# Gated convolution, linear attention and routed experts on image pairs

A Trainium2 kernel in raw Bass, and a series of changes to it. Each change is traced through the code, then its result is given.

The kernel takes 32 images as 16 pairs, with 64 channels of two images on 128 partitions and 1024 tokens along the free axis, two pairs (slots) per group and eight groups. `turns` pipelines the groups: while group `a` runs its dense stages (convolution, attention and four layer normalisations), the experts of the groups before it are computed and added into `XB`. TensorE writes the dense stages into `R[s]`, 1024 fp32 columns and so two PSUM banks per slot; ScalarE and VectorE read them out to `T1`, `T2`, `XN`, `U` and `XF`. For a layer normalisation, tokens are put on partitions, each run of 64 columns is squared, summed and scaled into `T1`, and `tokens` transposes `T1` back to channels on partitions. Every handover between engines is a counting semaphore, and `nth` turns a group, a slot and a half into the count to wait for.

## The inputs

The reference program's inputs, by name, type and shape:

~~~text
x: float32 [32, 64, 32, 32]
L0_conv_info_w: float32 [16, 64]
L0_conv_info_b: float32 [16]
L0_conv_mask_w: float32 [16, 64]
L0_conv_mask_b: float32 [16]
L0_conv_out_w: float32 [64, 256]
L0_conv_out_b: float32 [64]
L1_attn_Wq: float32 [64, 64]
L1_attn_Wk: float32 [64, 64]
L1_attn_Wv: float32 [64, 64]
L1_attn_Wm: float32 [64, 64]
L1_attn_W1: float32 [128, 128]
L1_attn_W2: float32 [128, 64]
L1_attn_g1: float32 [64]
L1_attn_b1: float32 [64]
L1_attn_g2: float32 [64]
L1_attn_b2: float32 [64]
L1_ffn_gate_w: float32 [64, 8]
L1_ffn_gate_b: float32 [8]
L1_ffn_W1: float32 [8, 64, 128]
L1_ffn_b1: float32 [8, 128]
L1_ffn_W2: float32 [8, 128, 64]
L1_ffn_b2: float32 [8, 64]
~~~

## The kernel

This version passes the check below. Parts that the changes do not touch are left out, as marked.

~~~python
from contextlib import ExitStack
import numpy as np
import concourse.bass as bass
from concourse import mybir
F32 = mybir.dt.float32
F32R = mybir.dt.float32r
I32 = mybir.dt.int32
ALU = mybir.AluOpType
ACT = mybir.ActivationFunctionType
AX_X = mybir.AxisListType.X
P = 128
C = 64
IMGS = 32
T = 1024
PAIRS = IMGS // 2
G = 2
GROUPS = PAIRS // G
CH = 512
NCH = T // CH
TB = T // P
IC = 16
E = 8
HD = 8
HID = 128
EP = E // 2
CH_UNITS = E * NCH
US = G * CH_UNITS
VW = P + 2
LN_EPS = 1e-5
ATT_EPS = 1e-6
LNS = 4
COLS = {}
# ... lines 33 to 40 left out
NW = _at
B_IM, B_OUT, G1, B1, G2, B2, B1E, B2E = 0, 1, 2, 3, 4, 5, 8, 16
NREP = 6
NSEL = 2 * EP
NORMS = 2 * TB
FAR = 1e30
HEADS = P // HD
RSQRT_GUESS = float(0x5F3759DF - 0x400000 - 0x80000000)
SCHEDULE = [
# ... lines 50 to 60 left out
CHAIN_STEPS = (1 + LNS) * 11
ROUTER_STEPS = 14
ROUTER = ("gates", "gate_exp", "choose_1", "choose_2", "gate_rows", "first_unit")
assert sum(n for _, n in SCHEDULE) == US
TAIL = sum(n for _, n in SCHEDULE[:[name for name, _ in SCHEDULE].index("first_unit")])
def build(nc, x, wpack, w1e, reps, out):
    xd = x.rearrange("(n two) c t -> n (two c) t", two=2)
    od = out.rearrange("(n two) c t -> n (two c) t", two=2)
    with ExitStack() as ctx:
        def sb(name, shape, dt=F32):
            return ctx.enter_context(nc.sbuf_tensor(name, shape, dt))
        def sem(name):
            return ctx.enter_context(nc.semaphore(name))
        def sems(name):
            return [sem(f"{name}{g}") for g in range(G)]
        W = sb("W", [P, NW])
        X = sb("X", [P, G, T])
        XB = sb("XB", [P, 2, G, T])
        XN = sb("XN", [P, G, T])
        T1 = sb("T1", [P, G, T])
        T2 = sb("T2", [P, G, T])
        BIG = sb("BIG", [P, G, 4, T])
        IM = sb("IM", [P, G, T], F32R)
        XF = sb("XF", [P, 2, G, T])
        CWB = sb("CWB", [P, G, E, T])
        RT = sb("RT", [P, G, 5 * P + NORMS])
        CWR = sb("CWR", [P, G, P])
        gates_hbm = nc.dram_tensor("gates_hbm", (G, 2 * E, T), F32).ap()
        KVM = sb("KVM", [P, G, P])
        KS = sb("KS", [P, G, HEADS])
        RZ = sb("RZ", [P, G, TB, HEADS])
        SM = sb("SM", [P, 4, G, NORMS])
        H = sb("H", [P, 2, 2, CH])
        TM = sb("TM", [P, 2, CH])
        WMC = sb("WMC", [P, P])
        W2C = sb("W2C", [P, C])
        W1G = sb("W1G", [P, HID])
        BH = sb("BH", [P, 1])
        BT = sb("BT", [P, 1])
        W1E = sb("W1E", [P, E, HID])
        B2S = sb("B2S", [P, 2, EP])
        REP = sb("REP", [P, NREP, P], F32R)
        ST = sb("ST", [P, G, 32])
        def psum(name, columns):
            return ctx.enter_context(nc.psum_tensor(name, [P, columns], F32))
        R = [psum(f"R{s}", T) for s in range(G)]
        HP = psum("HP", 2 * CH)
        YC = [psum(f"YC{k}", CH) for k in range(2)]
        def w(name, rows=slice(0, P)):
            a, n = COLS[name]
            return W[rows, a:a + n]
        def col(k, rows=slice(0, P)):
            a = COLS["cols"][0] + k
            return W[rows, a:a + 1]
        raw_reps = BIG[:, 0, 1:3, :].rearrange("p a t -> p (a t)")[:, 0:NREP * P]
        def half(c):
            return slice(c * CH, (c + 1) * CH)
        def token_blocks(c):
            return slice(c * TB // NCH, (c + 1) * TB // NCH)
        def img(k):
            return slice(k * C, (k + 1) * C)
        Q = [BIG[:, s, 0, :] for s in range(G)]
        K = [BIG[:, s, 1, :] for s in range(G)]
        V = [BIG[:, s, 2:4, :].rearrange("p a t -> p (a t)")[:, 0:TB * VW].rearrange("p (j c) -> p j c", c=VW)
             for s in range(G)]
        U = [[BIG[:, s, k, :] for k in range(2)] for s in range(G)]
        HA = [[BIG[:, s, 2 + k, :] for k in range(2)] for s in range(G)]
        w_in = sem("w_in")
        r_in = sem("r_in")
        e_in = sem("e_in")
        b_in = sem("b_in")
        act_prep = sem("act_prep")
        prep_pe = sem("prep_pe")
        prep_done = sem("prep_done")
        x_in = sems("x_in")
        gn_part = sem("gn_part")
        gn_stat = sem("gn_stat")
        gn_dev = sem("gn_dev")
        gn_avg = sem("gn_avg")
        gn_var = sem("gn_var")
        gn_done = sem("gn_done")
# ... lines 142 to 149 left out
        oc_act = sem("oc_act")
        x1_done = sem("x1_done")
        ln_ps = sem("ln_ps")
        ln_sq = sem("ln_sq")
        ln_stat = sem("ln_stat")
# ... lines 155 to 193 left out
        y_ps = sem("y_ps")
        comb_done = sem("comb_done")
        acc_done = sem("acc_done")
        out_done = sems("out_done")
        ones_set = sem("ones_set")
        dve_prep = sem("dve_prep")
        chain = sem("chain")
        router = sem("router")
        def pieces(slots):
            return [(s, c) for s in slots for c in range(NCH)]
        PIECES = pieces(range(G))
        def nth(n, s, c=None):
            if c is None:
                return (n - 1) * G + s + 1
            return ((n - 1) * G + s) * NCH + c + 1
        LAST = NCH - 1
        def unit(u):
            return u // CH_UNITS, u // NCH % E, u % NCH
        def gt(k):
            return RT[:, :, P * k:P * k + P]
        def rows(t):
            return t.rearrange("p g (r e) -> p g r e", e=E)
        def turn(a, b, c, par, parts):
            stages, started, left = {}, None, None
            if c is not None:
                ends, left = parts(None, c, 1 - par)
                stages["finish_1"] = ends.get("finish_1")
            if b is not None:
                ends, started = parts(None, b, par)
                stages["finish_0"] = ends.get("finish_0")
                routing, _ = parts(b, None, 1 - par)
                stages.update((name, routing.get(name)) for name in ROUTER)
            if a is not None:
                dense, _ = parts(a, None, par)
                stages.update((name, f) for name, f in dense.items()
                              if name not in ROUTER and not name.startswith("finish"))
            u = US - TAIL
            for name, units in SCHEDULE:
                if stages.get(name):
                    stages[name]()
                if name == "first_unit":
                    u, left = 0, started
                for _ in range(units if left else 0):
                    left(u)
                    u += 1
                if not left:
                    u += units
        def turns(eng, parts, apart=0):
            turn(0, None, None, 0, parts)
            turn(1, 0, None, 1, parts)
            with eng.Fori(0, GROUPS // 2 - 1 - apart) as i:
                turn(i * 2 + 2, i * 2 + 1, i * 2, 0, parts)
                turn(i * 2 + 3, i * 2 + 2, i * 2 + 1, 1, parts)
            for a in range(GROUPS - 2 * apart, GROUPS):
                turn(a, a - 1, a - 2, a % 2, parts)
            turn(None, GROUPS - 1, GROUPS - 2, 0, parts)
            turn(None, None, GROUPS - 1, 1, parts)
        def exists(g):
            return not isinstance(g, int) or 0 <= g < GROUPS
        def starting(a):
            return isinstance(a, int) and a == 0
        block = ctx.enter_context(nc.Block())
        @block.sync
        def _(sp):
# ... lines 258 to 263 left out
            for k in range(2):
                for q in range(2):
                    sp.dma_start(B2S[img(k), q, :], b2[img(q), :])\
                        .then_inc(b_in, 16)
            def parts(a, b, par):
                def attention_input():
                    for s in range(G):
                        sp.wait_ge(num_ps, nth(a + 1, s, LAST))
                        for k in range(2):
                            sp.dma_start(U[s][k][0:C, :], XN[img(k), s, :]).then_inc(u_in[s], 16)
                def next_input():
                    if isinstance(a, int) and a == GROUPS - 1:
                        return
                    for s in range(G):
                        sp.wait_ge(xs_done, nth(a + 1, s))
                        sp.dma_start(X[:, s, :], xd[a * G + G + s]).then_inc(x_in[s], 16)
                def gate_weights():
                    sp.wait_ge(cwt_done, a + 1)
                    for s in range(G):
                        sp.dma_start(gates_hbm[s].rearrange("r (j t) -> (r j) t", t=P), CWR[:, s, :]).then_inc(cw_out, 16)
                    sp.wait_ge(cw_out, (a + 1) * 16 * G)
                    spread(0)
                def spread(s):
                    for signal, experts in ((cw_first[s], slice(0, 2)), (cw_rest[s], slice(2, E))):
                        for k in range(2):
                            rows = gates_hbm[s, E * k:E * k + E, :][experts]
                            sp.dma_start(CWB[img(k), s, experts, :],
                                         rows.unsqueeze(0).broadcast_to([C, experts.stop - experts.start, T]))\
                                .then_inc(signal, 16)
                def last_weights():
                    if exists(a - 1):
                        sp.wait_ge(comb_done, a * US)
                    spread(1)
                def store(s):
                    sp.wait_ge(acc_done, b * US + (s + 1) * CH_UNITS)
                    sp.dma_start(od[b * G + s], XB[:, 1 - par, s, :]).then_inc(out_done[s], 16)
                return {"features_1": next_input, "message": attention_input, "gate_rows": gate_weights, "first_unit": last_weights, "finish_0": lambda: store(0),
                                  "finish_1": lambda: store(1)}, lambda u: None
# ... lines 302 to 305 left out
        def _(pe):
# ... lines 307 to 309 left out
            mm(YC[0][:, P:P + C], w("w2_t"), w("center")[:, 0:C], start=True, stop=True)
            mm(YC[0][:, P + C:P + C + 1], w("w1"), col(B1), start=True, stop=True).then_inc(prep_pe, 1)
            def parts(a, b, par):
                def group_stats():
                    for s in range(G):
                        pe.wait_ge(gn_stat, nth(a + 1, s))
                        if exists(a - 1):
                            pe.wait_ge(lg_done, nth(a, s))
                        mm(R[s][:, 0:2], w("pairavg"), ST[:, s, 12:14], start=True, stop=True).then_inc(gn_avg, 1)
                def info_mask(s):
                    pe.wait_ge(gn_done, nth(a + 1, s))
                    for c in range(NCH):
                        mm(R[s][img(c), half(c)], w("wim"), XN[:, s, half(c)], start=True, stop=True)\
                            .then_inc(im_ps, 1)
                def replicate(n):
                    if n == 0 and starting(a):
                        pe.wait_ge(prep_done, 1)
                        pe.wait_ge(act_prep, 2)
                    for s, c in PIECES:
                        if n == 0:
                            pe.wait_ge(hl_done, nth(a + 1, s, c))
                            if exists(a - 1):
                                pe.wait_ge(cwt_done, a)
                        elif n % 3 == 1:
                            pe.wait_ge(ir_done, nth(a * 2 + n // 3 + 1, s, c))
                        else:
                            pe.wait_ge(prod_done, nth(a * 4 + (n + 1) // 3 + n // 3, s, c))
                        mm(R[s][:, half(c)], REP[:, n, :], IM[:, s, half(c)], start=True, stop=True).then_inc(rep_ps, 1)
                def conv_out():
                    for s, c in PIECES:
                        pe.wait_ge(prod_done, nth(a * 4 + 4, s, c))
                        for h in range(2):
                            for k in range(2):
                                last = mm(R[s][img(k), half(c)], w("ow")[:, C * h:C * h + C],
                                          BIG[:, s, 2 * k + h, half(c)], start=(h == 0), stop=(h == 1))
                        last.then_inc(oc_ps, 1)
                def blocks(c):
                    return range(c * TB // NCH, (c + 1) * TB // NCH)
                def tokens(s, c, src):
                    for j in blocks(c):
                        last = nc.tensor.transpose(R[s][:, P * j:P * j + P], src[:, s, P * j:P * j + P], w("ident"))
                    return last
                def centre_1():
                    for s, c in PIECES:
                        pe.wait_ge(x1_done, nth(a + 1, s, c))
                        by_token(s, c, X, w("center")).then_inc(ln_ps, 1)
                def features(k, slots=range(G)):
                    for s, c in pieces(slots):
                        pe.wait_ge(ln_tok, nth(a * LNS + k, s, c))
                        tokens(s, c, T1).then_inc(ln_back, 1)
                def query():
                    for s, c in PIECES:
                        pe.wait_ge(xb_part, nth(a + 1, s, c))
                        mm(R[s][:, half(c)], w("wq"), XN[:, s, half(c)], start=True, stop=True).then_inc(qk_ps, 1)
                def by_token(s, c, src, weights):
                    for j in blocks(c):
                        last = mm(R[s][:, P * j:P * j + P], src[:, s, P * j:P * j + P], weights,
                                  start=True, stop=True)
                    return last
                def key():
                    for s, c in PIECES:
                        pe.wait_ge(qk_done, nth(a * 2 + 1, s, c))
                        by_token(s, c, XN, w("wk")).then_inc(qk_ps, 1)
                def value():
                    for s, c in PIECES:
                        pe.wait_ge(qk_done, nth(a * 2 + 2, s, c))
                        by_token(s, c, XN, w("wv")).then_inc(v_ps, 1)
                def key_value():
                    for s in range(G):
                        pe.wait_ge(v_done, nth(a + 1, s, LAST))
                        pe.wait_ge(ones_set, nth(a + 1, s))
                        for j in range(TB):
                            last = mm(R[s][:, 0:VW], K[s][:, P * j:P * j + P], V[s][:, j, :],
                                      start=(j == 0), stop=(j == TB - 1))
                        last.then_inc(kv_ps, 1)
                def denominator():
                    for s in range(G):
                        pe.wait_ge(kv_done, nth(a + 1, s))
                        for j in range(TB):
                            last = mm(R[s][:, HEADS * j:HEADS * j + HEADS], Q[s][:, P * j:P * j + P], KS[:, s, :],
                                      start=True, stop=True)
                        last.then_inc(den_ps, 1)
                def numerator():
                    for s, c in PIECES:
                        if c == 0:
                            pe.wait_ge(den_eps, nth(a + 1, s))
                        for j in blocks(c):
                            last = mm(R[s][:, P * j:P * j + P], Q[s][:, P * j:P * j + P], KVM[:, s, :],
                                      start=True, stop=True)
                        last.then_inc(num_ps, 1)
                def attended():
                    for s, c in PIECES:
                        pe.wait_ge(msg_done, nth(a + 1, s, c))
                        tokens(s, c, T2).then_inc(att_ps, 1)
                def message():
                    for s, c in PIECES:
                        pe.wait_ge(att_done, nth(a + 1, s, c))
                        by_token(s, c, T1, WMC[:, :]).then_inc(ln_ps, 1)
                def hidden(k):
                    for s, c in PIECES:
                        if k == 0:
                            pe.wait_ge(u_in[s], a * 32 + 32)
                            pe.wait_ge(msg_norm, nth(a + 1, s, c))
                        else:
                            pe.wait_ge(h_done, nth(a * 2 + 1, s, c))
                        mm(R[s][:, half(c)], W1G[:, :], U[s][k][:, half(c)], start=True, stop=True)\
                            .then_inc(h_ps, 1)
                def hidden_out():
                    for s, c in PIECES:
                        pe.wait_ge(h_done, nth(a * 2 + 2, s, c))
                        for k in range(2):
                            last = mm(R[s][img(k), half(c)], W2C[:, :], HA[s][k][:, half(c)],
                                      start=True, stop=True)
                        last.then_inc(y2_ps, 1)
                def tokens_3():
                    for s, c in PIECES:
                        pe.wait_ge(y2_done, nth(a + 1, s, c))
                        tokens(s, c, T1).then_inc(ln_ps, 1)
                def centre_4():
                    for s, c in PIECES:
                        pe.wait_ge(x2_done, nth(a + 1, s, c))
                        by_token(s, c, XB[:, par, :, :], w("center")).then_inc(ln_ps, 1)
                def gates():
                    for s, c in PIECES:
                        pe.wait_ge(xf_done, nth(a + 1, s, c))
                        for j in blocks(c):
                            last = mm(R[s][:, 2 * E * j:2 * E * (j + 1)], XF[:, par, s, P * j:P * j + P], w("gw"),
                                      start=True, stop=True)
                        if c == LAST:
                            last.then_inc(gate_ps, 1)
                def gate_rows():
                    pe.wait_ge(cw_done, a + 1)
                    if exists(a + 1):
                        pe.wait_ge(im_act, nth(a + 2, G - 1, LAST))
                    for s in range(G):
                        last = nc.tensor.transpose(R[s][:, 0:P], RT[:, s, 0:P], w("ident"))
                    last.then_inc(cwt_ps, 1)
                def hidden_layers(g, p, u):
                    s, e, c = unit(u)
                    if u == 0:
                        if starting(g):
                            pe.wait_ge(e_in, 16)
                        pe.wait_ge(xf_done, nth(g + 1, G - 1, LAST))
                    for k in range(2):
                        last = mm(HP[:, half(k)], W1E[img(k), e, :], XF[img(k), p, s, half(c)], start=True, stop=True)
                    last.then_inc(l1_ps, 1)
                def expert(u):
                    s, e, c = unit(u)
                    pe.wait_ge(gelu_done, b * US + u + 1)
                    if u + 1 < US:
                        hidden_layers(b, 1 - par, u + 1)
                    if u >= 2 or exists(b - 1):
                        pe.wait_ge(comb_done, b * US + u - 1)
                    for k in range(2):
                        last = mm(YC[u % 2][img(k), :], w("w2e")[:, C * e:C * e + C], H[:, u % 2, k, :],
                                  start=True, stop=True)
                    last.then_inc(y_ps, 1)
                return {
                    "group_stats": group_stats, "info_mask_0": lambda: info_mask(0), "info_mask_1": lambda: info_mask(1),
# ... lines 469 to 484 left out
        def _(act):
            f = nc.scalar.activation
            act.wait_ge(w_in, 16)
            f(BT[:, :], col(B_IM), ACT.Copy, scale=0.5).then_inc(act_prep, 1)
            act.wait_ge(r_in, 16)
            f(REP[:, :, :], raw_reps.rearrange("p (n c) -> p n c", c=P), ACT.Copy).then_inc(act_prep, 1)
            act.wait_ge(act_prep, 1)
            def parts(a, b, par):
                def info_mask(s):
                    for c in range(NCH):
                        act.wait_ge(im_ps, nth(a + 1, s, c))
                        info, mask = slice(C * c, C * c + 32), slice(C * c + 32, C * c + 64)
                        f(T1[0:32, s, half(c)], R[s][info, half(c)], ACT.Relu, bias=col(B_IM, info))
                        f(T1[32:64, s, half(c)], R[s][mask, half(c)], ACT.Tanh, bias=BT[mask, :], scale=0.5)\
                            .then_inc(im_act, 1)
                def info(k):
                    for s, c in PIECES:
                        act.wait_ge(rep_ps, nth(a * NREP + 3 * k + 1, s, c))
                        f(T2[:, s, half(c)], R[s][:, half(c)], ACT.Copy).then_inc(ir_done, 1)
                def conv_out():
                    for s, c in PIECES:
                        act.wait_ge(oc_ps, nth(a + 1, s, c))
                        f(T1[:, s, half(c)], R[s][:, half(c)], ACT.Relu, bias=col(B_OUT), scale=0.5).then_inc(oc_act, 1)
                def square(k):
                    for s, c in PIECES:
                        act.wait_ge(ln_ps, nth(a * LNS + k, s, c))
                        f(T2[:, s, half(c)], R[s][:, half(c)], ACT.Square).then_inc(ln_sq, 1)
                def features_1():
                    for s, c in PIECES:
                        act.wait_ge(ln_back, nth(a * LNS + 1, s, c))
                        f(XN[:, s, half(c)], R[s][:, half(c)], ACT.Copy)
                        if c == 0 and exists(a - 2):
                            act.wait_ge(out_done[s], a * 16 - 16)
                        f(XB[:, par, s, half(c)], R[s][:, half(c)], ACT.Identity, bias=col(B2)).then_inc(xb_part, 1)
                def message_norm():
                    for s, c in PIECES:
                        act.wait_ge(ln_back, nth(a * LNS + 2, s, c))
                        f(U[s][0][C:P, half(c)], R[s][img(0), half(c)], ACT.Copy)
                        f(U[s][1][C:P, half(c)], R[s][img(1), half(c)], ACT.Copy).then_inc(msg_norm, 1)
                def features_4(s):
                    copy_out(ln_back, a * LNS + 4, XF[:, par, :, :], xf_done, (s,))
                def copy_out(ready, n, dst, done, slots=range(G)):
                    for s, c in pieces(slots):
                        act.wait_ge(ready, nth(n, s, c))
                        f(dst[:, s, half(c)], R[s][:, half(c)], ACT.Copy).then_inc(done, 1)
                def exponential(n):
                    for s, c in PIECES:
                        act.wait_ge(qk_ps, nth(a * 2 + n, s, c))
                        f(T1[:, s, half(c)], R[s][:, half(c)], ACT.Exp).then_inc(qk_exp, 1)
                def value():
                    for s, c in PIECES:
                        act.wait_ge(v_ps, nth(a + 1, s, c))
                        f(V[s][:, token_blocks(c), 0:P], R[s][:, half(c)].rearrange("p (j c) -> p j c", c=P),
                          ACT.Copy).then_inc(v_done, 1)
                def hidden(k):
                    for s, c in PIECES:
                        act.wait_ge(h_ps, nth(a * 2 + k + 1, s, c))
                        f(HA[s][k][:, half(c)], R[s][:, half(c)], ACT.Relu, bias=BH[:, :]).then_inc(h_done, 1)
                def exponential_of_gates():
                    act.wait_ge(lg_shifted, a + 1)
                    f(gt(1), gt(0), ACT.Exp).then_inc(gate_exp, 1)
                def gelu(g, u):
                    e = unit(u)[1]
                    act.wait_ge(l1_ps, g * US + u + 1)
                    f(H[:, u % 2, :, :].rearrange("p k t -> p (k t)"), HP[:, :], ACT.Gelu, bias=col(B1E + e))\
                        .then_inc(gelu_done, 1)
                def expert(u):
                    if u + 1 < US:
                        gelu(b, u + 1)
# ... lines 554 to 568 left out
        def _(pool):
            def parts(a, b, par):
                def residual():
                    for s in range(G):
                        pool.wait_ge(xb_part, nth(a + 1, s, LAST))
                        nc.gpsimd.tensor_tensor(XB[:, par, s, :], XB[:, par, s, :], X[:, s, :], ALU.add)\
                            .then_inc(xs_done, 1)
                def expert(u):
                    s, e, c = unit(u)
                    pool.wait_ge(comb_done, b * US + u + 1)
                    acc = XB[:, 1 - par, s, half(c)]
                    nc.gpsimd.tensor_tensor(acc, TM[:, u % 2, :], acc, ALU.add).then_inc(acc_done, 1)
                return {"features_1": residual}, expert
            turns(pool, parts)
        @block.vector
        def _(dve):
            v = nc.vector
            def prepare():
                dve.wait_ge(w_in, 16)
                v.tensor_scalar(W1G[:, :], w("w1"), col(G1), None, ALU.mult).then_inc(dve_prep, 1)
                dve.wait_ge(prep_pe, 1)
                v.tensor_copy(WMC[:, :], YC[0][:, 0:P]).then_inc(dve_prep, 1)
                v.tensor_copy(W2C[:, :], YC[0][:, P:P + C]).then_inc(dve_prep, 1)
                v.tensor_copy(BH[:, :], YC[0][:, P + C:P + C + 1]).then_inc(dve_prep, 1)
                dve.wait_ge(dve_prep, 4)
                v.memset(ST[:, 0, 30:31], 0.0).then_inc(prep_done, 1)
            def parts(a, b, par):
                steps = {chain: 0, router: 0}
                def link(ins, signal=chain, per_group=CHAIN_STEPS):
                    steps[signal] += 1
                    ins.then_inc(signal, 1)
                    dve.wait_ge(signal, a * per_group + steps[signal])
                def router_link(ins):
                    link(ins, router, ROUTER_STEPS)
                def rsqrt(n):
                    hz, t, y = (SM[:, k, :, 0:n] for k in (1, 2, 3))
                    link(v.tensor_scalar(y.bitcast(I32), hz.bitcast(I32), -0.5, RSQRT_GUESS, ALU.mult, ALU.add))
                    for _ in range(3):
                        link(v.tensor_tensor(t, y, y, ALU.mult))
                        link(v.tensor_tensor(t, t, hz, ALU.mult))
                        link(v.scalar_tensor_tensor(out=y, in0=t, scalar=-1.5, in1=y, op0=ALU.add, op1=ALU.mult))
                def channel_stats():
                    for s in range(G):
                        dve.wait_ge(x_in[s], a * 16 + 16)
                        for c in range(NCH):
                            ins = v.bn_stats(ST[:, s, 6 * c:6 * c + 6], X[:, s, half(c)])
                        ins.then_inc(gn_part, 1)
                    for s in range(G):
                        dve.wait_ge(gn_part, nth(a + 1, s))
                        v.memset(ST[:, s, 31:32], 0.0)
                        v.bn_aggr(ST[:, s, 12:14], ST[:, s, 0:12]).then_inc(gn_stat, 1)
                    if starting(a):
                        prepare()
                def group_stats():
# ... lines 623 to 627 left out
                    for s in range(G):
                        dve.wait_ge(gn_dev, nth(a + 1, s))
                        v.scalar_tensor_tensor(out=SM[:, 0, s, 0:1], in0=ST[:, s, 14:15], scalar=ST[:, s, 14:15],
                                               in1=R[s][:, 1:2], op0=ALU.mult, op1=ALU.add).then_inc(gn_var, 1)
                    dve.wait_ge(gn_var, nth(a + 1, G - 1))
                    link(v.tensor_scalar(SM[:, 1, :, 0:1], SM[:, 0, :, 0:1], LN_EPS, 0.5, ALU.add, ALU.mult))
                    rsqrt(1)
                def group_norm():
                    for s in range(G):
                        if exists(a - 1):
                            dve.wait_ge(u_in[s], a * 32)
                        v.tensor_scalar(XN[:, s, :], X[:, s, :], R[s][:, 0:1], SM[:, 3, s, 0:1],
                                        ALU.subtract, ALU.mult).then_inc(gn_done, 1)
                def info_mask(s):
                    for c in range(NCH):
                        dve.wait_ge(im_act, nth(a + 1, s, c))
                        high = IM[0:C, s, half(c)]
                        v.tensor_copy(high, T1[0:C, s, half(c)]).then_inc(hl_high, 1)
                        dve.wait_ge(hl_high, nth(a + 1, s, c))
                        v.tensor_tensor(IM[C:P, s, half(c)], T1[0:C, s, half(c)], high.bitcast(F32),
                                        ALU.subtract).then_inc(hl_done, 1)
                def product(k, h):
                    for s, c in PIECES:
                        if h == 0:
                            dve.wait_ge(ir_done, nth(a * 2 + k + 1, s, c))
                        dve.wait_ge(rep_ps, nth(a * NREP + 3 * k + h + 2, s, c))
                        v.scalar_tensor_tensor(out=BIG[:, s, 2 * k + h, half(c)], in0=R[s][:, half(c)], scalar=1.0,
                                               in1=T2[:, s, half(c)], op0=ALU.add, op1=ALU.mult)\
                            .then_inc(prod_done, 1)
                def conv_out():
                    for s, c in PIECES:
                        dve.wait_ge(oc_act, nth(a + 1, s, c))
                        v.tensor_tensor(X[:, s, half(c)], X[:, s, half(c)], T1[:, s, half(c)], ALU.add)\
                            .then_inc(x1_done, 1)
                        if c == LAST:
                            v.memset(V[s][:, :, P:VW], 1.0).then_inc(ones_set, 1)
                def norms(t):
                    return t.rearrange("p (n c) -> p n c", c=C)
                def some_norms(c):
                    return slice(c * NORMS // NCH, (c + 1) * NORMS // NCH)
                def squares(k):
                    for s, c in PIECES:
                        dve.wait_ge(ln_sq, nth(a * LNS + k, s, c))
                        v.reduce_sum(SM[:, 0, s, some_norms(c)], norms(T2[:, s, half(c)]), AX_X).then_inc(ln_stat, 1)
                def rstd(k):
                    dve.wait_ge(ln_stat, nth(a * LNS + k, G - 1, LAST))
                    link(v.tensor_scalar(SM[:, 1, :, :], SM[:, 0, :, :], 0.5 / C, 0.5 * LN_EPS,
                                         ALU.mult, ALU.add))
                    rsqrt(NORMS)
                def scale(s):
                    for c in range(NCH):
                        v.tensor_tensor(norms(T1[:, s, half(c)]), norms(R[s][:, half(c)]),
                                        SM[:, 3, s, some_norms(c)].unsqueeze(2)
                                        .broadcast_to([P, NORMS // NCH, C]), ALU.mult).then_inc(ln_tok, 1)
                def elu_plus_one(n, dst):
                    for s, c in PIECES:
                        dve.wait_ge(qk_exp, nth(a * 2 + n, s, c))
                        v.tensor_scalar(T1[:, s, half(c)], T1[:, s, half(c)], 1.0, None, ALU.min).then_inc(qk_min, 1)
                    for s, c in PIECES:
                        dve.wait_ge(qk_min, nth(a * 2 + n, s, c))
                        v.scalar_tensor_tensor(out=dst[s][:, half(c)], in0=R[s][:, half(c)], scalar=0.0, in1=T1[:, s, half(c)],
                                               op0=ALU.max, op1=ALU.add).then_inc(qk_done, 1)
                def key_value():
                    for s in range(G):
                        dve.wait_ge(kv_ps, nth(a + 1, s))
                        v.tensor_tensor(KVM[:, s, :], R[s][:, 0:P], w("headmask"), ALU.mult)
                        v.tensor_scalar(KS[:, s, :], w("headmask").rearrange("p (h d) -> p h d", d=HD)[:, :, 0],
                                        R[s][:, P:P + 1], None, ALU.mult)\
                            .then_inc(kv_done, 1)
                def denominator():
                    for s in range(G):
                        dve.wait_ge(den_ps, nth(a + 1, s))
                        v.tensor_scalar(RZ[:, s, :, :], R[s][:, 0:TB * HEADS].rearrange("p (j h) -> p j h", h=HEADS),
                                        ATT_EPS, None, ALU.add).then_inc(den_eps, 1)
                    for s in range(G):
                        dve.wait_ge(den_eps, nth(a + 1, s))
                        v.reciprocal(RZ[:, s, :, :], RZ[:, s, :, :]).then_inc(den_done, 1)
                def numerator():
                    for s, c in PIECES:
                        if c == 0:
                            dve.wait_ge(den_done, nth(a + 1, s))
                        dve.wait_ge(num_ps, nth(a + 1, s, c))
                        v.tensor_tensor(T2[:, s, half(c)].rearrange("p (h d) -> p h d", d=HD),
                                        R[s][:, half(c)].rearrange("p (h d) -> p h d", d=HD),
                                        RZ[:, s, token_blocks(c), :].rearrange("p j h -> p (j h)").unsqueeze(2)
                                        .broadcast_to([P, TB * HEADS // NCH, HD]), ALU.mult).then_inc(msg_done, 1)
                def features_3():
                    for s, c in PIECES:
                        if c == 0:
                            dve.wait_ge(xs_done, nth(a + 1, s))
                        dve.wait_ge(ln_back, nth(a * LNS + 3, s, c))
                        v.scalar_tensor_tensor(out=XB[:, par, s, half(c)], in0=R[s][:, half(c)], scalar=col(G2),
                                               in1=XB[:, par, s, half(c)], op0=ALU.mult, op1=ALU.add)\
                            .then_inc(x2_done, 1)
                best = RT[:, :, 5 * P:5 * P + NORMS]
                def per_token(t):
                    return t.unsqueeze(3).broadcast_to([P, G, 2 * TB, E])
                def first_largest(values, chosen):
                    router_link(v.scalar_tensor_tensor(out=chosen, in0=values, scalar=0.0, op0=ALU.is_equal, op1=ALU.mult,
                                                in1=w("rank").unsqueeze(1).broadcast_to([P, G, P])))
                    router_link(v.reduce_max(best, rows(chosen), AX_X))
                    router_link(v.tensor_tensor(rows(chosen), rows(chosen), per_token(best), ALU.is_equal))
                def below_largest(t):
                    router_link(v.reduce_max(best, rows(t), AX_X))
                    return v.tensor_tensor(rows(t), rows(t), per_token(best), ALU.subtract)
                def gates():
                    for s in range(G):
                        dve.wait_ge(gate_ps, nth(a + 1, s))
                        v.tensor_tensor(RT[:, s, 0:P], R[s][:, 0:P], w("gb"), ALU.add).then_inc(lg_done, 1)
                    dve.wait_ge(lg_done, nth(a + 1, G - 1))
                    below_largest(gt(0)).then_inc(lg_shifted, 1)
                def choose_1():
                    dve.wait_ge(lg_shifted, a + 1)
                    first_largest(gt(0), gt(2))
                    router_link(v.scalar_tensor_tensor(out=gt(3), in0=gt(2), scalar=-FAR, in1=gt(0),
                                                op0=ALU.mult, op1=ALU.add))
                def choose_2():
# ... lines 745 to 751 left out
                    for s in range(G):
                        for k in range(2):
                            ins = v.tensor_tensor(
                                RT[:, s, k * C:k * C + C].rearrange("p (e j) -> p j e", e=E),
                                RT[:, s, 2 * P:3 * P].rearrange("p (j k e) -> p j k e", k=2, e=E)[:, :, k, :],
                                best[:, s, :].rearrange("p (j k) -> p j k", k=2)[:, :, k].unsqueeze(2)
                                .broadcast_to([P, TB, E]), ALU.mult)
                    ins.then_inc(cw_done, 1)
                def gate_rows():
                    assert steps[router] == ROUTER_STEPS
                    dve.wait_ge(cwt_ps, a + 1)
                    for s in range(G):
                        if exists(a - 1):
                            dve.wait_ge(cw_out, a * 16 * G)
                        ins = v.tensor_copy(CWR[:, s, :], R[s][:, 0:P])
                    ins.then_inc(cwt_done, 1)
                def expert(u):
                    s, e, c = unit(u)
                    if u == 0 and starting(b):
                        dve.wait_ge(b_in, 64)
                    if u >= 2 or exists(b - 1):
                        dve.wait_ge(acc_done, b * US + u - 1)
                    dve.wait_ge(y_ps, b * US + u + 1)
                    if e < 3 and e != 1 and c == 0:
                        dve.wait_ge(cw_rest[s] if e else cw_first[s], b * 32 + 32)
                    v.scalar_tensor_tensor(out=TM[:, u % 2, :], in0=YC[u % 2][:, :], scalar=B2S[:, e % 2, e // 2:e // 2 + 1], in1=CWB[:, s, e, half(c)],
                                           op0=ALU.add, op1=ALU.mult).then_inc(comb_done, 1)
                return {
                    "channel_stats": channel_stats, "group_stats": group_stats, "group_norm": group_norm,
                    "info_mask_0": lambda: info_mask(0), "info_mask_1": lambda: info_mask(1),
                    "low_0": lambda: product(0, 0), "high_0": lambda: product(0, 1),
                    "low_1": lambda: product(1, 0), "high_1": lambda: product(1, 1),
                    "conv_out": conv_out,
                    "centre_1": lambda: squares(1), "rstd_1": lambda: rstd(1), "norm_1_0": lambda: scale(0), "norm_1_1": lambda: scale(1),
                    "query": lambda: elu_plus_one(1, Q), "key": lambda: elu_plus_one(2, K),
                    "key_value": key_value, "denominator": denominator, "numerator": numerator,
                    "message": lambda: squares(2), "rstd_2": lambda: rstd(2), "norm_2_0": lambda: scale(0), "norm_2_1": lambda: scale(1),
                    "tokens_3": lambda: squares(3), "rstd_3": lambda: rstd(3), "norm_3_0": lambda: scale(0), "norm_3_1": lambda: scale(1),
                    "features_3": features_3,
                    "centre_4": lambda: squares(4), "rstd_4": lambda: rstd(4), "norm_4_0": lambda: scale(0), "norm_4_1": lambda: scale(1),
                    "gates": gates,
                    "choose_1": choose_1, "choose_2": choose_2, "gate_rows": gate_rows,
                }, expert
            turns(dve, parts)
def kernel(**inputs):
    import concourse.bacc as bacc
    from concourse.bass_utils import run_bass_kernel_spmd
    f = lambda n: np.asarray(inputs[n])
    wp = np.zeros((P, NW), np.float32)
    def put(name, a, rows=0, at=0):
        a = np.atleast_2d(a)
        c = COLS[name][0] + at
        wp[rows:rows + a.shape[0], c:c + a.shape[1]] = a
    info, mask, ow = f("L0_conv_info_w"), f("L0_conv_mask_w"), f("L0_conv_out_w")
    wm, w1, w2 = f("L1_attn_Wm"), f("L1_attn_W1"), f("L1_attn_W2")
    centre = np.eye(C, dtype=np.float32) - np.float32(1 / C)
    for k in range(2):
        r = k * C
        put("wim", info.T, r, IC * k)
        put("wim", mask.T, r, 2 * IC + IC * k)
        put("center", centre, r, r)
        put("wq", f("L1_attn_Wq"), r, r)
        put("wk", f("L1_attn_Wk"), r, r)
# ... lines 815 to 834 left out
    put("gb", np.broadcast_to(np.tile(f("L1_ffn_gate_b"), 2 * TB), (P, 2 * TB * E)))
    put("rank", np.broadcast_to(np.tile(np.arange(E, 0, -1, dtype=np.float32), 2 * TB), (P, 2 * TB * E)))
# ... lines 837 to 855 left out
    aps = [nc.dram_tensor(n, a.shape, F32, kind="ExternalInput").ap() for n, a in arrays.items()]
    out = nc.dram_tensor("out", (IMGS, C, T), F32, kind="ExternalOutput").ap()
# ... lines 858 to 861 left out
~~~

## The check

Each version is built for the chip and then run in the instruction-level simulator with its race detector on. The run must end, and the outputs must be finite and agree with the reference within bounds. A version can fail by a data race (a PSUM bank conflict among them), a semaphore race, a deadlock, NaN or inf, wrong values, a read of memory that it has not written, or a refusal by the build. The simulator fills memory that was never written with NaN and refuses most reads of bytes that still belong to an earlier tile.

## Change 1, to the kernel above

~~~diff
--- before.py
+++ after.py
@@ -349,13 +349,20 @@
                     for j in blocks(c):
                         last = nc.tensor.transpose(R[s][:, P * j:P * j + P], src[:, s, P * j:P * j + P], w("ident"))
                     return last
+                def image_tiles(s, src, weights):
+                    for j in range(TB):
+                        for k in range(2):
+                            last = mm(R[s][:, CH * k + C * j:CH * k + C * j + C], src[img(k), s, P * j:P * j + P],
+                                      weights[img(k), img(k)], start=True, stop=True)
+                    return last
                 def centre_1():
-                    for s, c in PIECES:
-                        pe.wait_ge(x1_done, nth(a + 1, s, c))
-                        by_token(s, c, X, w("center")).then_inc(ln_ps, 1)
+                    for s in range(G):
+                        pe.wait_ge(x1_done, nth(a + 1, s, LAST))
+                        image_tiles(s, X, w("center")).then_inc(ln_ps, NCH)
                 def features(k, slots=range(G)):
                     for s, c in pieces(slots):
-                        pe.wait_ge(ln_tok, nth(a * LNS + k, s, c))
+                        if c == 0 or k == 3:
+                            pe.wait_ge(ln_tok, nth(a * LNS + k, s, c if k == 3 else LAST))
                         tokens(s, c, T1).then_inc(ln_back, 1)
                 def query():
                     for s, c in PIECES:
@@ -402,9 +409,9 @@
                         pe.wait_ge(msg_done, nth(a + 1, s, c))
                         tokens(s, c, T2).then_inc(att_ps, 1)
                 def message():
-                    for s, c in PIECES:
-                        pe.wait_ge(att_done, nth(a + 1, s, c))
-                        by_token(s, c, T1, WMC[:, :]).then_inc(ln_ps, 1)
+                    for s in range(G):
+                        pe.wait_ge(att_done, nth(a + 1, s, LAST))
+                        image_tiles(s, T1, WMC).then_inc(ln_ps, NCH)
                 def hidden(k):
                     for s, c in PIECES:
                         if k == 0:
@@ -426,9 +433,9 @@
                         pe.wait_ge(y2_done, nth(a + 1, s, c))
                         tokens(s, c, T1).then_inc(ln_ps, 1)
                 def centre_4():
-                    for s, c in PIECES:
-                        pe.wait_ge(x2_done, nth(a + 1, s, c))
-                        by_token(s, c, XB[:, par, :, :], w("center")).then_inc(ln_ps, 1)
+                    for s in range(G):
+                        pe.wait_ge(x2_done, nth(a + 1, s, LAST))
+                        image_tiles(s, XB[:, par, :, :], w("center")).then_inc(ln_ps, NCH)
                 def gates():
                     for s, c in PIECES:
                         pe.wait_ge(xf_done, nth(a + 1, s, c))
@@ -674,6 +681,11 @@
                     link(v.tensor_scalar(SM[:, 1, :, :], SM[:, 0, :, :], 0.5 / C, 0.5 * LN_EPS,
                                          ALU.mult, ALU.add))
                     rsqrt(NORMS)
+                def scale_images(s):
+                    for k in range(2):
+                        v.tensor_tensor(T1[:, s, :].rearrange("p (j k c) -> p k j c", k=2, c=C)[:, k, :, :], norms(R[s][:, half(k)]),
+                                        SM[:, 3, s, some_norms(k)].unsqueeze(2)
+                                        .broadcast_to([P, NORMS // 2, C]), ALU.mult).then_inc(ln_tok, 1)
                 def scale(s):
                     for c in range(NCH):
                         v.tensor_tensor(norms(T1[:, s, half(c)]), norms(R[s][:, half(c)]),
@@ -782,13 +794,13 @@
                     "low_0": lambda: product(0, 0), "high_0": lambda: product(0, 1),
                     "low_1": lambda: product(1, 0), "high_1": lambda: product(1, 1),
                     "conv_out": conv_out,
-                    "centre_1": lambda: squares(1), "rstd_1": lambda: rstd(1), "norm_1_0": lambda: scale(0), "norm_1_1": lambda: scale(1),
+                    "centre_1": lambda: squares(1), "rstd_1": lambda: rstd(1), "norm_1_0": lambda: scale_images(0), "norm_1_1": lambda: scale_images(1),
                     "query": lambda: elu_plus_one(1, Q), "key": lambda: elu_plus_one(2, K),
                     "key_value": key_value, "denominator": denominator, "numerator": numerator,
-                    "message": lambda: squares(2), "rstd_2": lambda: rstd(2), "norm_2_0": lambda: scale(0), "norm_2_1": lambda: scale(1),
+                    "message": lambda: squares(2), "rstd_2": lambda: rstd(2), "norm_2_0": lambda: scale_images(0), "norm_2_1": lambda: scale_images(1),
                     "tokens_3": lambda: squares(3), "rstd_3": lambda: rstd(3), "norm_3_0": lambda: scale(0), "norm_3_1": lambda: scale(1),
                     "features_3": features_3,
-                    "centre_4": lambda: squares(4), "rstd_4": lambda: rstd(4), "norm_4_0": lambda: scale(0), "norm_4_1": lambda: scale(1),
+                    "centre_4": lambda: squares(4), "rstd_4": lambda: rstd(4), "norm_4_0": lambda: scale_images(0), "norm_4_1": lambda: scale_images(1),
                     "gates": gates,
                     "choose_1": choose_1, "choose_2": choose_2, "gate_rows": gate_rows,
                 }, expert
~~~

The change computes `centre_1`, `message` and `centre_4` one image at a time through `image_tiles`, waits once per slot, and has `scale_images` write the normalised values to `T1`. Two things are to be checked: whether `scale_images` maps the image-major columns of `R[s]` back to the token order that `tokens` reads, and whether the `ln_ps` and `ln_tok` counts still cover every piece their waiters use.

`image_tiles` puts block `j` of image `k` at column `CH * k + C * j`, that is 512k + 64j. `scale_images` reads `half(k)` with `some_norms(k)`, statistics 8k to 8k+7, which `squares` summed from those same columns. Its view `"p (j k c) -> p k j c"` writes `T1` column 128j + 64k + c. `tokens` then transposes columns 128j to 128j+127, so image 0 lands on partitions 0–63 and image 1 on 64–127. Token order is restored.

Image 0 fills bank 0 of `R[s]` and image 1 bank 1, so the two row halves of the array never share a bank. Only the sixteenth matmul increments `ln_ps`, by `NCH`, and matmuls complete in program order (the Trainium skill, PSUM page). Both `square` counts of a slot are reached once both banks are finished.

`ln_tok` rises once per image, 2 per slot. `features` waits at `c == 0` for `LAST`, so all of `T1` is written and both banks read before the transposes. `x1_done`, `att_done` and `x2_done` at `LAST` likewise cover both halves of the sources.

Verdict: it passes the check.

Result: the version passed the check.

## Change 2, on top of change 1

~~~diff
--- before.py
+++ after.py
@@ -794,13 +794,13 @@
                     "low_0": lambda: product(0, 0), "high_0": lambda: product(0, 1),
                     "low_1": lambda: product(1, 0), "high_1": lambda: product(1, 1),
                     "conv_out": conv_out,
-                    "centre_1": lambda: squares(1), "rstd_1": lambda: rstd(1), "norm_1_0": lambda: scale_images(0), "norm_1_1": lambda: scale_images(1),
+                    "centre_1": lambda: squares(1), "rstd_1": lambda: rstd(1), "norm_1_0": lambda: scale(0), "norm_1_1": lambda: scale(1),
                     "query": lambda: elu_plus_one(1, Q), "key": lambda: elu_plus_one(2, K),
                     "key_value": key_value, "denominator": denominator, "numerator": numerator,
-                    "message": lambda: squares(2), "rstd_2": lambda: rstd(2), "norm_2_0": lambda: scale_images(0), "norm_2_1": lambda: scale_images(1),
+                    "message": lambda: squares(2), "rstd_2": lambda: rstd(2), "norm_2_0": lambda: scale(0), "norm_2_1": lambda: scale(1),
                     "tokens_3": lambda: squares(3), "rstd_3": lambda: rstd(3), "norm_3_0": lambda: scale(0), "norm_3_1": lambda: scale(1),
                     "features_3": features_3,
-                    "centre_4": lambda: squares(4), "rstd_4": lambda: rstd(4), "norm_4_0": lambda: scale_images(0), "norm_4_1": lambda: scale_images(1),
+                    "centre_4": lambda: squares(4), "rstd_4": lambda: rstd(4), "norm_4_0": lambda: scale(0), "norm_4_1": lambda: scale(1),
                     "gates": gates,
                     "choose_1": choose_1, "choose_2": choose_2, "gate_rows": gate_rows,
                 }, expert
~~~

The change makes the first, second and fourth normalisations call `scale` instead of `scale_images`, while `image_tiles` still fills `R[s]` for them. Two things are to be checked: whether `scale` leaves `T1` in the column order that `tokens` expects after `image_tiles`, and whether the `ln_tok` wait in `features` covers all of `T1` and `R[s]` that the transposes touch.

`image_tiles` stores block `j` of image `k` at `R[s]` column 512k + 64j. `scale` multiplies `R[s][:, half(c)]` into `T1[:, s, half(c)]`, column for column, so `T1` stays image-major. `tokens` takes 128 adjacent columns and puts the first 64 on the partitions of image 0 and the next 64 on those of image 1. At position 0 the second 64 columns are image 0, block 1, so image 1's tokens 0–127 receive image 0's tokens 128–255. Position `j` gets image j // 4, blocks 2(j % 4) and 2(j % 4) + 1. Only image 0 at position 0 and image 1 at position 7 are right, 2 of 16.

`scale` adds 1 to `ln_tok` per half, 2 per slot, and `features` waits at `c == 0` for `LAST` when `k` is not 3. Both halves of `T1` are written and both banks read before a transpose starts, so the ordering holds.

`features_1`, `message_norm` and `features_4` copy these misplaced blocks to `XN` and `XB`, `U` and `XF`, while `residual` adds `X` in true order. The outputs are finite but mix tokens and images.

Verdict: it gives wrong values.

Result: the version gave wrong values.

~~~text
output 0 (32, 64, 32, 32): relative error 8.018e-01 (under 2e-2 is asked for); farthest at (17, 35, 17, 15): 0.5970544815063477 for -11.651508331298828
~~~

## Change 3, on top of change 1

~~~diff
--- before.py
+++ after.py
@@ -409,9 +409,9 @@
                         pe.wait_ge(msg_done, nth(a + 1, s, c))
                         tokens(s, c, T2).then_inc(att_ps, 1)
                 def message():
-                    for s in range(G):
-                        pe.wait_ge(att_done, nth(a + 1, s, LAST))
-                        image_tiles(s, T1, WMC).then_inc(ln_ps, NCH)
+                    for s, c in PIECES:
+                        pe.wait_ge(att_done, nth(a + 1, s, c))
+                        by_token(s, c, T1, WMC[:, :]).then_inc(ln_ps, 1)
                 def hidden(k):
                     for s, c in PIECES:
                         if k == 0:
~~~

The change returns `message` to per-piece waits and `by_token` with the whole of `WMC`, while the second normalisation still runs `scale_images`. Two things are to be checked: whether the `ln_ps` increments of `message` match the piece each waiter counts for, and whether the column order that `by_token` gives `R[s]` is the one `scale_images` reads when it writes `T1`.

`message` now adds 1 to `ln_ps` per piece, 2 per slot, and `square(2)` waits for `nth(a * LNS + k, s, c)`, the count of its own piece. `by_token(s, c, ...)` writes blocks 4c to 4c+3, columns 512c to 512c+511, which is one bank. A `square` that reads half `c` therefore meets a finished bank, and the counts hold.

`by_token` with the full `WMC` puts block `j` of image `k` at column 128j + 64k. `scale_images` reads column 512k + 64j as if block `j` of image `k` stood there, and writes it to `T1` column 128j + 64k. What stands at 512k + 64j is block 4k + j // 2 of image j % 2. For k = 0 and j = 1 that is image 1, block 0, written where image 0, block 1 belongs. Source and target agree only at (k, j) = (0, 0) and (1, 7), 2 of 16.

Each run of 64 has its own correct scale, but fourteen of the sixteen land in the wrong place. `message_norm` copies the transposed result into `U[s][0][C:P, half(c)]` and `U[s][1][C:P, half(c)]`, beside features of other tokens and the other image, so `hidden` computes wrong values.

Verdict: it gives wrong values.

Result: the version gave wrong values.

~~~text
output 0 (32, 64, 32, 32): relative error 2.327e-01 (under 2e-2 is asked for); farthest at (8, 23, 23, 19): -1.583672285079956 for 4.04150915145874
~~~

## Change 4, on top of change 1

~~~diff
--- before.py
+++ after.py
@@ -433,9 +433,9 @@
                         pe.wait_ge(y2_done, nth(a + 1, s, c))
                         tokens(s, c, T1).then_inc(ln_ps, 1)
                 def centre_4():
-                    for s in range(G):
-                        pe.wait_ge(x2_done, nth(a + 1, s, LAST))
-                        image_tiles(s, XB[:, par, :, :], w("center")).then_inc(ln_ps, NCH)
+                    for s, c in PIECES:
+                        pe.wait_ge(x2_done, nth(a + 1, s, c))
+                        by_token(s, c, XB[:, par, :, :], w("center")).then_inc(ln_ps, 1)
                 def gates():
                     for s, c in PIECES:
                         pe.wait_ge(xf_done, nth(a + 1, s, c))
~~~

The change returns `centre_4` to per-piece waits on `x2_done` and `by_token` over both images, while the fourth normalisation still runs `scale_images`. Two things are to be checked: whether the layout `by_token` leaves in `R[s]` agrees with the one `scale_images` assumes for `T1`, and whether each `x2_done` wait covers the part of `XB` and `R[s]` its matmuls touch.

`by_token` on `XB[:, par, :, :]` puts block `j` of image `k` at `R[s]` column 128j + 64k. The fourth normalisation still runs `scale_images`, which takes column 512k + 64j for that block and writes `T1` column 128j + 64k. The run really standing at 512k + 64j is block 4k + j // 2 of image j % 2. For k = 1 and j = 0 it is image 0, block 4, and it goes where image 1, block 0 belongs. Fourteen of the sixteen runs per slot are misplaced; only (0, 0) and (1, 7) agree.

`features_3` on VectorE reads `R[s][:, half(c)]`, writes `XB[:, par, s, half(c)]` and then increments `x2_done`. `centre_4` waits for that same piece, and `by_token` reads and overwrites only columns 512c to 512c+511. The waits cover everything the matmuls touch.

`tokens` transposes the scrambled `T1`, and `features_4` copies it to `XF`. `gates` and `hidden_layers` then route and compute other tokens' features, while `expert` adds the results into `XB`, which is in true token order. The run ends with wrong values.

Verdict: it gives wrong values.

Result: the version gave wrong values.

~~~text
output 0 (32, 64, 32, 32): relative error 4.549e-01 (under 2e-2 is asked for); farthest at (0, 35, 25, 15): -4.430332183837891 for 3.7661564350128174
~~~
